# A change to a kernel

A Trainium2 kernel in Tile for eight cores. Each change is traced through the code before it is run; then its result is given, and at the end why.

## The inputs

From the reference program:

~~~python
kernel_name = 'mk_recurrent_d1_jaxref_r8_0770d9'
_drawn_inputs = setup_float32
def setup_float32(seed: int=0):
    np.random.seed(seed)
    _w = jnp.asarray
    def _L0_attn_setup():
        import jax, jax.numpy as jnp
        import numpy as np
        K_FACTOR = 0.5
        key = jax.random.key(0)
        k1, k2, k3, k4 = jax.random.split(key, 4)
        B, S, H, I = (1, 256, 512, 1376)
        x = jax.random.normal(k1, (B, S, H), dtype=jnp.float32)
        w_gate = jax.random.normal(k2, (I, H), dtype=jnp.float32) * 0.02
        w_up = jax.random.normal(k3, (I, H), dtype=jnp.float32) * 0.02
        w_down = jax.random.normal(k4, (H, I), dtype=jnp.float32) * 0.02
        return {'x': x, 'w_gate': w_gate, 'w_up': w_up, 'w_down': w_down}
    _L0_attn_in = _L0_attn_setup()
    def _L0_ffn_setup():
        import jax, jax.numpy as jnp
        import numpy as np
        DIM = 512
        INTER = 128
        E = 16
        GROUPS = 4
        LIM = 2
        K = 2
        SHARED_INTER = 2 * INTER
        SCALE = 1.0
        key = jax.random.key(0)
        ks = jax.random.split(key, 16)
        def n(k, shape, s=0.02):
            return jax.random.normal(k, shape, jnp.float32) * s
        return {'x': jax.random.normal(ks[0], (1, 256, DIM), jnp.float32), 'router_w': n(ks[1], (DIM, E)), 'router_b': n(ks[2], (E,)), 'router_bias': n(ks[3], (E,), 1.0), 'ew1': n(ks[4], (E, DIM, INTER)), 'eb1': n(ks[5], (E, INTER)), 'ew2': n(ks[6], (E, DIM, INTER)), 'eb2': n(ks[7], (E, INTER)), 'ew3': n(ks[8], (E, INTER, DIM)), 'eb3': n(ks[9], (E, DIM)), 'sw1': n(ks[10], (DIM, SHARED_INTER)), 'sb1': n(ks[11], (SHARED_INTER,)), 'sw2': n(ks[12], (DIM, SHARED_INTER)), 'sb2': n(ks[13], (SHARED_INTER,)), 'sw3': n(ks[14], (SHARED_INTER, DIM)), 'sb3': n(ks[15], (DIM,))}
    _L0_ffn_in = _L0_ffn_setup()
    _d = {'L0_attn_x': _L0_attn_in['x'], 'L0_attn_w_gate': _L0_attn_in['w_gate'], 'L0_attn_w_up': _L0_attn_in['w_up'], 'L0_attn_w_down': _L0_attn_in['w_down'], 'L0_ffn_router_w': _L0_ffn_in['router_w'], 'L0_ffn_router_b': _L0_ffn_in['router_b'], 'L0_ffn_router_bias': _L0_ffn_in['router_bias'], 'L0_ffn_ew1': _L0_ffn_in['ew1'], 'L0_ffn_eb1': _L0_ffn_in['eb1'], 'L0_ffn_ew2': _L0_ffn_in['ew2'], 'L0_ffn_eb2': _L0_ffn_in['eb2'], 'L0_ffn_ew3': _L0_ffn_in['ew3'], 'L0_ffn_eb3': _L0_ffn_in['eb3'], 'L0_ffn_sw1': _L0_ffn_in['sw1'], 'L0_ffn_sb1': _L0_ffn_in['sb1'], 'L0_ffn_sw2': _L0_ffn_in['sw2'], 'L0_ffn_sb2': _L0_ffn_in['sb2'], 'L0_ffn_sw3': _L0_ffn_in['sw3'], 'L0_ffn_sb3': _L0_ffn_in['sb3']}
    _x0 = _d['L0_attn_x']
    _d['L0_attn_x'] = jax.random.normal(jax.random.fold_in(jax.random.key(0), 1), (4, 256, 512), dtype=_x0.dtype)
    del _x0
    return _d
def setup_float32(seed=0):
    import zlib
    import numpy as np
    out = dict(_drawn_inputs(seed))
    spreads = {}
    factors = {}
    for name, (base, spread) in spreads.items():
        noise = np.random.default_rng([zlib.crc32(name.encode()), seed]).standard_normal(out[name].shape)
        drawn = base * np.exp(spread * noise) if base else spread * noise
        out[name] = jnp.asarray(drawn.astype(out[name].dtype))
    for name, factor in factors.items():
        out[name] = (out[name] * factor).astype(out[name].dtype)
    return out
def setup_inputs():
    return {k: jnp.asarray(v).astype(jnp.bfloat16) for k, v in setup_float32(0).items()}
~~~

## The kernel

This version passes the check below.

~~~python
import math
from contextlib import ExitStack
from concourse import mybir
import concourse.bass as bass
from concourse.libnrt import PhysicalAddress, get_dma_mask_from_physical, logical_to_physical_core_id
from concourse.masks import make_identity
F32 = mybir.dt.float32
BF = mybir.dt.bfloat16
FP16 = mybir.dt.float16
ACT = mybir.ActivationFunctionType
OP = mybir.AluOpType
AX = mybir.AxisListType
C8 = ("core_a", "core_b", "hbm")
GROUPS8 = [list(range(8))]
N_I = 1376
SL = 172
KEEP = N_I - N_I // 2
ROUNDS = 8
P1, P2, P3 = 0.72, 0.90, 2.0
def input_shard_spec():
    return {
        "L0_attn_x": (("core_a", "core_b"), "hbm", None),
        "L0_attn_w_up": (C8, None),
        "L0_attn_w_down": (C8, None),
        "L0_ffn_ew1": (C8, None, None),
        "L0_ffn_ew2": (C8, None, None),
        "L0_ffn_ew3": (C8, None, None),
        "L0_ffn_eb1": (C8, None),
        "L0_ffn_eb2": (C8, None),
    }
def kernel(tc, ins, outs):
    nc = tc.nc
    ins = {k: v[:] for k, v in ins.items()}
    out = outs[0][:]
    with ExitStack() as ctx:
        sb = ctx.enter_context(tc.sbuf_pool(name="sb", bufs=1))
        ps = ctx.enter_context(tc.psum_pool(name="ps", bufs=8))
        def bank(dt=F32):
            return ps.tile([128, 512 if dt == F32 else 1024], dt, name="bank")
        xA = sb.tile([128, 8, 4, 128], BF, name="xA")
        gD = nc.dram_tensor("gate_rows", [2, 8, 128], BF)
        u = sb.tile([128, 8, SL], BF, name="u")
        wdA = sb.tile([128, 8, 11, 64], BF, name="wdA")
        yrecv = [sb.tile([128, 8, 256], BF, name=f"yrecv{c}") for c in range(2)]
        oA = [sb.tile([128, 8, 256], BF, name=f"oA{c}") for c in range(2)]
        ctx.enter_context(tc.manual_schedule())
        cc = ctx.enter_context(tc.collective(
            replica_groups=GROUPS8, sems=8,
            shared_outs=[xA[:], gD[:], u[:], wdA[:], *(t[:] for t in yrecv), *(t[:] for t in oA)]))
        def send(i, dst, src, **kw):
            cc.remote_dma_broadcast_einops(dst, src, remote_sem=cc.sems[i], **kw)
        def arrive(i, acq):
            cc.wait_inc(cc.sems[i], 16, acquire=[acq])
        x = sb.tile([128, 512], BF, name="x")
        nc.sync.dma_start(out=x[:], in_=ins["L0_attn_x"].rearrange("a p d -> (a p) d"))
        wg = sb.tile([128, 11, 512], BF, name="wg")
        gsrc = ins["L0_attn_w_gate"]
        nc.scalar.dma_start(out=wg[:, 0:4, :], in_=gsrc[0:512].rearrange("(j r) d -> r j d", j=4))
        nc.sync.dma_start(out=wg[:, 4:8, :], in_=gsrc[512:1024].rearrange("(j r) d -> r j d", j=4))
        rw = sb.tile([128, 4, 16], BF, name="rw")
        nc.scalar.dma_start(out=rw[:], in_=ins["L0_ffn_router_w"].rearrange("(p k) e -> p k e", k=4))
        rb = sb.tile([1, 2, 16], BF, name="rb")
        nc.sync.dma_start(out=rb[:, 0, :], in_=ins["L0_ffn_router_b"].rearrange("(o e) -> o e", o=1))
        nc.scalar.dma_start(out=rb[:, 1, :], in_=ins["L0_ffn_router_bias"].rearrange("(o e) -> o e", o=1))
        nc.sync.dma_start(out=wg[:, 8:10, :], in_=gsrc[1024:1280].rearrange("(j r) d -> r j d", j=2))
        nc.scalar.dma_start(out=wg[0:96, 10, :], in_=gsrc[1280:1376])
        wu = sb.tile([86, 2, 512], BF, name="wu")
        nc.sync.dma_start(out=wu[:], in_=ins["L0_attn_w_up"].rearrange("(j r) d -> r j d", j=2))
        warm = sb.tile([128, 512], BF, name="warm")
        nc.vector.memset(warm[:], 0.0)
        nhalf = sb.tile([128, 1], F32, name="nhalf")
        nc.vector.memset(nhalf[:], -0.5)
        ones = sb.tile([1, 128], BF, name="ones")
        nc.vector.memset(ones[:], 1.0)
        tab = sb.tile([1, 1], BF, name="tab")
        nc.scalar.activation(tab[:], warm[0:1, 0:1], ACT.Silu)
        gm8 = sb.tile([128, 8], F32, name="gm8")
        nc.vector.memset(gm8[:], -1e30)
        wdT = sb.tile([128, 11, 64], BF, name="wdT")
        nc.vector.memset(wdT[:, 10, :], 0.0)
        gT = sb.tile([33, 128], BF, name="gT")
        b3 = sb.tile([33, 512], BF, name="b3")
        nc.vector.memset(gT[:], 0.0)
        nc.vector.memset(gT[32:33, :], 1.0)
        nc.vector.memset(b3[:], 0.0)
        ident = sb.tile([128, 128], BF, name="ident")
        make_identity(nc, ident[:])
        wtab = sb.tile([128, ROUNDS], F32, name="wtab")
        for r in range(ROUNDS):
            nc.vector.memset(wtab[:, r:r + 1], 2.0 ** (-r))
        p12 = sb.tile([128, 2], F32, name="p12")
        nc.vector.memset(p12[:, 0:1], P1)
        nc.vector.memset(p12[:, 1:2], P2)
        cmid = sb.tile([128, 3], F32, name="cmid")
        cqtr = sb.tile([128, 3], F32, name="cqtr")
        mids = (P1 / 2, (P1 + P2) / 2, (P2 + P3) / 2)
        qtrs = (P1 / 2, (P2 - P1) / 2, (P3 - P2) / 2)
        for t, vals in ((cmid, mids), (cqtr, qtrs)):
            nc.vector.memset(t[:, 0:1], vals[1] - vals[0])
            nc.vector.memset(t[:, 1:2], vals[2] - vals[1])
            nc.vector.memset(t[:, 2:3], vals[0])
        for t in oA:
            nc.vector.memset(t[:], 0.0)
        cnt3 = sb.tile([128, 3], F32, name="cnt3")
        nc.vector.memset(cnt3[:], 2.0 * N_I)
        wps = bank()
        for i in range(8):
            nc.tensor.matmul(wps[:], lhsT=warm[:, 0:128], rhs=warm[:], start=True, stop=True)
        st = sb.tile([128, 6], F32, name="st")
        nc.vector.bn_stats(st[:], x[:])
        mv = sb.tile([128, 2], F32, name="mv")
        nc.vector.bn_aggr(mv[:], st[:])
        rstd = sb.tile([128, 1], F32, name="rstd")
        ve = sb.tile([128, 1], F32, name="ve")
        nc.vector.tensor_scalar(ve[:], mv[:, 1:2], 1e-5, None, OP.add)
        nc.gpsimd.tensor_tensor(rstd[:], ve[:], nhalf[:], OP.pow)
        xn = sb.tile([128, 512], BF, name="xn")
        nc.vector.tensor_scalar(xn[:], x[:], mv[:, 0:1], rstd[:], OP.subtract, OP.mult)
        wgT = [sb.tile([128, 4, 512], BF, name=f"wgT{q}") for q in range(3)]
        s = sb.tile([128, N_I], FP16, name="s")
        v = sb.tile([128, N_I], FP16, name="v")
        vsum = sb.tile([128, 3], F32, name="vsum")
        gw = [min(512, N_I - 512 * q) for q in range(3)]
        def gate_T(q, k2, eng):
            n = gw[q]
            pt = bank(BF)
            for kk in range(2):
                k = 2 * k2 + kk
                for jj in range((n + 127) // 128):
                    w = min(128, n - 128 * jj)
                    nc.tensor.transpose(pt[:, kk * 512 + jj * 128:kk * 512 + jj * 128 + w],
                                        wg[0:w, 4 * q + jj, k::4], ident[0:w, 0:w])
            dst = wgT[q][:, 2 * k2:2 * k2 + 2, 0:n]
            src = pt[:].rearrange("p (k i) -> p k i", k=2)[:, :, 0:n]
            if eng == "act":
                nc.scalar.copy(dst, src)
            else:
                nc.vector.tensor_copy(dst, src)
        def gate_mm(q):
            n = gw[q]
            pg = bank()
            for k in range(4):
                nc.tensor.matmul(pg[:, 0:n], lhsT=xnT[:, k, :], rhs=wgT[q][:, k, 0:n], start=(k == 0), stop=(k == 3))
            nc.scalar.activation(s[:, 512 * q:512 * q + n], pg[:, 0:n], ACT.Silu)
        def gate_abs(q):
            sl = slice(512 * q, 512 * q + gw[q])
            nc.vector.scalar_tensor_tensor(v[:, sl], s[:, sl], -1.0, s[:, sl], OP.mult, OP.max,
                                           accum_out=vsum[:, q:q + 1])
        gate_T(0, 0, "act")
        xnT = sb.tile([128, 4, 128], BF, name="xnT")
        pt = bank(BF)
        for k in range(4):
            nc.tensor.transpose(pt[:, k * 128:(k + 1) * 128], xn[:, k::4], ident[:])
        nc.vector.tensor_copy(xnT[:].rearrange("p k t -> p (k t)"), pt[:, 0:512])
        send(0, xA[:].rearrange("p c k r -> p c (k r)"), xnT[:].rearrange("p k r -> p (k r)"), repeat="R p f -> S p R f")
        w1 = sb.tile([128, 2, 4, 128], BF, name="w1")
        nc.gpsimd.memset(w1[:, 0, 0, 0:2], 0.0)
        gate_T(0, 1, "dve")
        lg = bank()
        for k in range(4):
            nc.tensor.matmul(lg[:, 0:16], lhsT=xnT[:, k, :], rhs=rw[:, k, :], start=(k == 0), stop=False)
        nc.tensor.matmul(lg[:, 0:16], lhsT=ones[:], rhs=rb[:, 0, :], start=False, stop=True)
        nc.tensor.matmul(lg[:, 16:32], lhsT=ones[:], rhs=rb[:, 1, :], start=True, stop=True)
        gate_T(1, 0, "act")
        nmax = sb.tile([128, 1], F32, name="nmax")
        nc.vector.tensor_reduce(nmax[:], lg[:, 0:16], AX.X, OP.max, negate=True)
        rbias = sb.tile([128, 16], F32, name="rbias")
        nc.vector.tensor_copy(rbias[:], lg[:, 16:32])
        nc.vector.tensor_scalar(nmax[:], nmax[:], 0.5, None, OP.mult)
        th = sb.tile([128, 16], F32, name="th")
        nc.scalar.activation(th[:], lg[:, 0:16], ACT.Tanh, bias=nmax[:], scale=0.5)
        gate_T(1, 1, "dve")
        den = sb.tile([128, 16], F32, name="den")
        nc.vector.tensor_scalar(den[:], th[:], -1.0, 1.0, OP.mult, OP.add)
        rden = sb.tile([128, 16], F32, name="rden")
        nc.vector.reciprocal(rden[:], den[:])
        gate_mm(0)
        gate_T(2, 0, "dve")
        ex = sb.tile([128, 16], F32, name="ex")
        esum = sb.tile([128, 1], F32, name="esum")
        nc.vector.scalar_tensor_tensor(ex[:], th[:], 1.0, rden[:], OP.add, OP.mult, accum_out=esum[:])
        gate_T(2, 1, "act")
        wuT = sb.tile([128, 4, SL], BF, name="wuT")
        for j in range(2):
            pt = bank(BF)
            for k in range(4):
                nc.tensor.transpose(pt[:, k * 86:(k + 1) * 86], wu[:, j, k::4], ident[0:86, 0:86])
            nc.scalar.copy(wuT[:, :, j * 86:(j + 1) * 86], pt[:, 0:344].rearrange("p (k r) -> p k r", k=4))
        gate_abs(0)
        rsum = sb.tile([128, 1], F32, name="rsum")
        nc.vector.reciprocal(rsum[:], esum[:])
        sc = sb.tile([128, 16], F32, name="sc")
        nc.vector.scalar_tensor_tensor(sc[:], ex[:], rsum[:], rbias[:], OP.mult, OP.add)
        nc.vector.tensor_reduce(gm8[:, 0:4], sc[:].rearrange("p (g e) -> p g e", g=4), AX.X, OP.max)
        gate_mm(1)
        gate_abs(1)
        m8 = sb.tile([128, 8], F32, name="m8")
        nc.vector.max(m8[:], gm8[:])
        pen = sb.tile([128, 4], F32, name="pen")
        nc.vector.tensor_scalar(pen[:], gm8[:, 0:4], m8[:, 1:2], None, OP.is_ge)
        gate_mm(2)
        gate_abs(2)
        nc.vector.tensor_scalar(pen[:], pen[:], 1.0, 1e30, OP.subtract, OP.mult)
        w2 = sb.tile([128, 2, 4, 128], BF, name="w2")
        w3 = sb.tile([128, 2, 512], BF, name="w3")
        wd = sb.tile([64, N_I], BF, name="wd")
        brow = sb.tile([8, 128], BF, name="brow")
        sw1 = sb.tile([128, 4, 256], BF, name="sw1")
        sw2 = sb.tile([128, 4, 256], BF, name="sw2")
        sw3 = sb.tile([128, 2, 512], BF, name="sw3")
        grep = sb.tile([128, 2, 1024], BF, name="grep")
        nc.sync.dma_start(out=w1[:], in_=ins["L0_ffn_ew1"].rearrange("e (p k) n -> p e (k n)", k=4))
        nc.sync.dma_start(out=w2[:], in_=ins["L0_ffn_ew2"].rearrange("e (p k) n -> p e (k n)", k=4))
        nc.sync.dma_start(out=brow[0:2, :], in_=ins["L0_ffn_eb1"])
        nc.sync.dma_start(out=brow[2:4, :], in_=ins["L0_ffn_eb2"])
        nc.sync.dma_start(out=brow[4:6, :], in_=ins["L0_ffn_sb1"].rearrange("(j n) -> j n", j=2))
        nc.sync.dma_start(out=brow[6:8, :], in_=ins["L0_ffn_sb2"].rearrange("(j n) -> j n", j=2))
        nc.sync.dma_start(out=w3[:], in_=ins["L0_ffn_ew3"].rearrange("e p n -> p e n"))
        nc.sync.dma_start(out=wd[:], in_=ins["L0_attn_w_down"])
        mean = sb.tile([128, 1], F32, name="mean")
        vm = sb.tile([128, 3], F32, name="vm")
        nc.vector.tensor_scalar(vm[:], vsum[:], 1.0 / N_I, None, OP.mult, OP.add, accum_out=mean[:])
        msk = sb.tile([128, 16], F32, name="msk")
        nc.vector.tensor_tensor(msk[:].rearrange("p (g e) -> p g e", g=4), sc[:].rearrange("p (g e) -> p g e", g=4),
                                pen[:].unsqueeze(2).to_broadcast([128, 4, 4]), OP.add)
        t12 = sb.tile([128, 2], F32, name="t12")
        nc.vector.tensor_scalar(t12[:], p12[:], mean[:], None, OP.mult)
        e8 = sb.tile([128, 8], F32, name="e8")
        nc.vector.max(e8[:], msk[:])
        junk = sb.tile([128, N_I], FP16, name="junk")
        gate = sb.tile([128, 16], BF, name="gate")
        for i in range(2):
            nc.vector.tensor_scalar(junk[:], v[:], t12[:, i:i + 1], None, OP.is_ge, OP.add, accum_out=cnt3[:, i:i + 1])
            if i == 0:
                nc.vector.scalar_tensor_tensor(gate[:], msk[:], e8[:, 1:2], sc[:], OP.is_ge, OP.mult)
        um = sb.tile([128, 3], F32, name="um")
        nc.vector.tensor_scalar(um[:], cnt3[:], KEEP - 0.5, mean[:], OP.is_ge, OP.mult)
        thr = sb.tile([128, 1], F32, name="thr")
        qt = sb.tile([128, 1], F32, name="qt")
        ju = sb.tile([128, 3], F32, name="ju")
        ju2 = sb.tile([128, 3], F32, name="ju2")
        nc.vector.scalar_tensor_tensor(ju[:], um[:], 1.0, cmid[:], OP.mult, OP.mult, accum_out=thr[:])
        nc.vector.scalar_tensor_tensor(ju2[:], um[:], 1.0, cqtr[:], OP.mult, OP.mult, accum_out=qt[:])
        wd_r = sb.tile([128, ROUNDS], F32, name="wd_r")
        cnt = sb.tile([128, 1], F32, name="cnt")
        stp = sb.tile([128, 1], F32, name="stp")
        def bisect(r):
            nc.vector.tensor_scalar(junk[:], v[:], thr[:], None, OP.is_ge, OP.add, accum_out=cnt[:])
            if r == 0:
                nc.vector.tensor_scalar(wd_r[:], wtab[:], qt[:], None, OP.mult)
            last = r == ROUNDS - 1
            nc.vector.tensor_scalar(stp[:], cnt[:], KEEP - 0.5, 1.0 if last else 0.5, OP.is_ge, OP.subtract)
            nc.vector.scalar_tensor_tensor(thr[:], stp[:], wd_r[:, r:r + 1], thr[:], OP.mult, OP.add)
        arrive(0, xA[:])
        usend = sb.tile([128, 8, SL], BF, name="usend")
        def up(t2):
            pu = bank()
            for tt in range(2):
                for k in range(4):
                    nc.tensor.matmul(pu[:, tt * SL:(tt + 1) * SL], lhsT=xA[:, 2 * t2 + tt, k, :], rhs=wuT[:, k, :],
                                     start=(k == 0), stop=(k == 3))
            nc.scalar.copy(usend[:, 2 * t2:2 * t2 + 2, :].rearrange("p a f -> p (a f)"), pu[:, 0:344])
        for t2 in range(4):
            up(t2)
        pt = bank(BF)
        nc.tensor.transpose(pt[0:16, 0:128], gate[:], ident[:])
        nc.scalar.copy(gT[0:16, :], pt[0:16, 0:128])
        send(2, u[:], usend[:], rearrange="R p S f -> S p R f")
        send(1, gD[:], gT[0:16, :], rearrange="R (S e) t -> S e R t")
        nc.gpsimd.memset(sw1[:, 0, 0:2], 0.0)
        arrive(1, gD[:])
        nc.sync.dma_start(out=grep[:].rearrange("p e t -> p (e t)"),
                          in_=gD[:].rearrange("e r t -> (e r t)").rearrange("(o f) -> o f", o=1).to_broadcast([128, 2048]))
        nc.sync.dma_start(out=sw1[:], in_=ins["L0_ffn_sw1"].rearrange("(p k) n -> p k n", k=4))
        nc.sync.dma_start(out=sw2[:], in_=ins["L0_ffn_sw2"].rearrange("(p k) n -> p k n", k=4))
        nc.sync.dma_start(out=sw3[:], in_=ins["L0_ffn_sw3"].rearrange("(j p) n -> p j n", j=2))
        nc.sync.dma_start(out=b3[0:16, :], in_=ins["L0_ffn_eb3"])
        nc.sync.dma_start(out=b3[32:33, :], in_=ins["L0_ffn_sb3"].rearrange("(o e) -> o e", o=1))
        p = sb.tile([128, N_I], BF, name="p")
        uf = u[:].rearrange("p c f -> p (c f)")
        bT = sb.tile([128, 8], F32, name="bT")
        pt = bank(BF)
        nc.tensor.transpose(pt[:, 0:8], brow[:], ident[0:8, 0:8])
        nc.scalar.copy(bT[:], pt[:, 0:8])
        h = sb.tile([128, 2, 8, 128], BF, name="h")
        ysend = [sb.tile([128, 8, 256], BF, name=f"ysend{c}") for c in range(2)]
        sas = {}
        def hid(hf, e):
            sa = sb.tile([128, 512], BF, name=f"sa{hf}{e}")
            sbb = sb.tile([128, 512], BF, name=f"sbb{hf}{e}")
            for w, dst, fn, b in ((w1, sa, ACT.Silu, 0), (w2, sbb, ACT.Identity, 2)):
                pa = bank()
                for k in range(4):
                    nc.tensor.matmul(pa[:], lhsT=w[:, e, k, :], rhs=xA[:, 4 * hf:4 * hf + 4, k, :],
                                     start=(k == 0), stop=(k == 3))
                nc.scalar.activation(dst[:], pa[:], fn, bias=bT[:, b + e:b + e + 1])
            sas[hf, e] = sa, sbb
        def hmul(hf, e, eng):
            sa, sbb = sas[hf, e]
            eng.tensor_tensor(sa[:], sa[:], sbb[:], OP.mult)
        def hgate(hf, e, eng):
            sa, _ = sas[hf, e]
            eng.tensor_tensor(h[:, e, 4 * hf:4 * hf + 4, :].rearrange("p c t -> p (c t)"), sa[:],
                                    grep[:, e, 512 * hf:512 * hf + 512], OP.mult)
        def yout(c, t2):
            py = bank()
            for tt in range(2):
                for e in range(2):
                    nc.tensor.matmul(py[:, 256 * tt:256 * tt + 256], lhsT=h[:, e, 2 * t2 + tt, :],
                                     rhs=w3[:, e, 256 * c:256 * c + 256], start=(e == 0), stop=(e == 1))
            nc.scalar.copy(ysend[c][:, 2 * t2:2 * t2 + 2, :].rearrange("p t f -> p (t f)"), py[:])
        def pmul(lo, hi):
            nc.gpsimd.tensor_tensor(p[:, lo:hi], s[:, lo:hi], uf[:, lo:hi], OP.mult)
        hid(0, 0)
        hmul(0, 0, nc.gpsimd)
        hid(0, 1)
        arrive(2, u[:])
        hgate(0, 0, nc.gpsimd)
        hmul(0, 1, nc.gpsimd)
        hgate(0, 1, nc.gpsimd)
        for r in range(5):
            bisect(r)
        pt = bank(BF)
        for j in range(11):
            w = min(128, N_I - 128 * j)
            nc.tensor.transpose(pt[0:w, j * 64:(j + 1) * 64], wd[:, 128 * j:128 * j + w], ident[0:64, 0:64])
        nc.scalar.copy(wdT[:, 0:10, :].rearrange("p j h -> p (j h)"), pt[:, 0:640])
        nc.scalar.copy(wdT[0:96, 10, :], pt[0:96, 640:704])
        send(3, wdA[:].rearrange("p c k r -> p c (k r)"), wdT[:].rearrange("p k r -> p (k r)"), repeat="R p f -> S p R f")
        hid(1, 0)
        hmul(1, 0, nc.gpsimd)
        pmul(0, N_I)
        hgate(1, 0, nc.vector)
        hid(1, 1)
        bisect(5)
        hmul(1, 1, nc.vector)
        hgate(1, 1, nc.vector)
        for c in range(2):
            for t2 in range(2):
                yout(c, t2)
        pa = bank()
        for m, w in enumerate((sw1, sw2)):
            for j in range(2):
                q = 2 * m + j
                for k in range(4):
                    nc.tensor.matmul(pa[:, q * 128:(q + 1) * 128], lhsT=w[:, k, j * 128:(j + 1) * 128],
                                     rhs=xnT[:, k, :], start=(k == 0), stop=(k == 3))
        hs = sb.tile([128, 4, 128], BF, name="hs")
        for j in range(2):
            nc.scalar.activation(hs[:, j, :], pa[:, j * 128:(j + 1) * 128], ACT.Silu, bias=bT[:, 4 + j:5 + j])
        for j in range(2):
            nc.scalar.activation(hs[:, 2 + j, :], pa[:, (2 + j) * 128:(3 + j) * 128], ACT.Identity,
                                 bias=bT[:, 6 + j:7 + j])
        nc.gpsimd.tensor_tensor(hs[:, 0:2, :], hs[:, 0:2, :], hs[:, 2:4, :], OP.mult)
        for c in range(2):
            for t2 in range(2, 4):
                yout(c, t2)
            send(4 + c, yrecv[c][:], ysend[c][:], rearrange="R p S f -> S p R f")
        bisect(6)
        bisect(7)
        hm = sb.tile([128, N_I], BF, name="hm")
        hT = sb.tile([128, 11, 128], BF, name="hT")
        tiles = [[(j, min(128, N_I - 128 * j)) for j in js] for js in ((0, 1), (2, 3, 4), (5, 6, 7), (8, 9, 10))]
        for tl in tiles:
            lo, hi = 128 * tl[0][0], 128 * tl[-1][0] + tl[-1][1]
            nc.vector.scalar_tensor_tensor(hm[:, lo:hi], v[:, lo:hi], thr[:], p[:, lo:hi], OP.is_ge, OP.mult)
        arrive(3, wdA[:])
        yo = [bank() for c in range(2)]
        po = [bank() for c in range(2)]
        for c in range(2):
            cs = slice(256 * c, 256 * c + 256)
            nc.tensor.matmul(yo[c][:, 0:256], lhsT=gT[:], rhs=b3[:, cs], start=True, stop=False)
            for j in range(2):
                nc.tensor.matmul(yo[c][:, 0:256], lhsT=hs[:, j, :], rhs=sw3[:, j, cs], start=False, stop=False)
        def hT_chunk(q):
            pt = bank(BF)
            for jj, (j, w) in enumerate(tiles[q]):
                nc.tensor.transpose(pt[0:w, jj * 128:(jj + 1) * 128], hm[:, 128 * j:128 * j + w], ident[:])
            full = [j for j, w in tiles[q] if w == 128]
            nc.scalar.copy(hT[:, full[0]:full[-1] + 1, :].rearrange("p j t -> p (j t)"), pt[:, 0:len(full) * 128])
            if len(full) < len(tiles[q]):
                nc.scalar.copy(hT[0:96, 10, :], pt[0:96, len(full) * 128:(len(full) + 1) * 128])
        def down(c, q):
            for j, w in tiles[q]:
                nc.tensor.matmul(po[c][:, 0:256], lhsT=hT[0:w, j, :], rhs=wdA[0:w, 4 * c:4 * c + 4, j, :],
                                 start=(j == 0), stop=(j == 10))
        ys = [[sb.tile([128, n, 256], BF, name=f"ys{c}{n}") for n in (4, 2, 1)] for c in range(2)]
        g = [sb.tile([128, 256], F32, name=f"g{c}") for c in range(2)]
        o1 = [sb.tile([128, 256], F32, name=f"o1{c}") for c in range(2)]
        def ysum(c):
            arrive(4 + c, yrecv[c][:])
            src = yrecv[c]
            for dst, n in zip(ys[c], (4, 2, 1)):
                nc.vector.tensor_tensor(dst[:], src[:, 0:n, :], src[:, n:2 * n, :], OP.add)
                src = dst
        def fin(c):
            cs = slice(256 * c, 256 * c + 256)
            nc.tensor.matmul(yo[c][:, 0:256], lhsT=ident[:], rhs=ys[c][2][:, 0, :], start=False, stop=True)
            nc.scalar.activation(g[c][:], yo[c][:, 0:256], ACT.Silu)
            nc.vector.tensor_tensor(o1[c][:], po[c][:, 0:256], g[c][:], OP.mult)
            nc.vector.tensor_tensor(oA[c][:, 0, :], o1[c][:], x[:, cs], OP.add)
        hT_chunk(0)
        hT_chunk(1)
        ysum(0)
        ysum(1)
        down(0, 0)
        hT_chunk(2)
        down(0, 1)
        hT_chunk(3)
        down(0, 2)
        down(0, 3)
        fin(0)
        for q in range(4):
            down(1, q)
        fin(1)
        for arm in tc.SwitchCoreId([mybir.EngineType.Pool], n=128):
            rank = arm.logical % 8
            def phys(r):
                return logical_to_physical_core_id(arm.logical - rank + r, arm.node_id_4)
            root = PhysicalAddress.from_phys(phys(0), node_id=arm.node_id_4)
            for c in range(2):
                if rank:
                    cc.remote_dma(oA[c][:, rank, :], oA[c][:, 0, :], remote_sem=cc.sems[6 + c], pid=root.pnc,
                                  routing_id=root.rid, dma_engine_mask=get_dma_mask_from_physical(phys(rank), phys(0)))
                else:
                    inc = sum(bin(get_dma_mask_from_physical(phys(r), phys(0))).count("1") for r in range(1, 8))
                    cc.wait_inc(cc.sems[6 + c], inc, acquire=[oA[c][:]])
        for c in range(2):
            nc.sync.dma_start(out=out.rearrange("a (b p) d -> p (a b) d", p=128)[:, :, 256 * c:256 * c + 256], in_=oA[c][:])
~~~

## The check

Each version is built for the chip and then run in the instruction-level simulator with its race detector on. The run must end, and the outputs must be finite and agree with the reference within bounds. A version can fail by a data race, a semaphore race, a deadlock, NaN or inf, wrong values, a read of memory that it has not written, or a refusal by the build. The simulator fills memory that was never written with NaN and refuses most reads of bytes that still belong to an earlier tile. Tile gives a tile its slot at its first write; tiles of one tag take their slots in the order in which the code first writes them, while other ready work may be reordered; a deadlock over slots is found when the kernel is built. The race detector takes semaphore waits and drains, with what follows from them, as order. Queue order serves between TensorE's matmuls and transposes, except in the row-tile case below; on another engine it does not order a compute instruction's write after an earlier compute instruction's read, whatever the distance. It also counts as data races, when nothing orders them, two engines on one PSUM bank and 32-partition quadrant, reads included; two matmuls from different row tiles of one tiling mode into one bank and quadrant; and two Pool instructions in which different Q7 cores both read or both write the same 16 partitions, the cores being counted from each operand's start partition. A wait on an engine's compute instruction covers its earlier compute instructions. Most reads of SBUF or PSUM bytes last written under another tensor's name are refused, padding included.

## Change 1, to the kernel above

~~~diff
--- before.py
+++ after.py
@@ -99,8 +99,6 @@
             nc.vector.memset(t[:, 0:1], vals[1] - vals[0])
             nc.vector.memset(t[:, 1:2], vals[2] - vals[1])
             nc.vector.memset(t[:, 2:3], vals[0])
-        for t in oA:
-            nc.vector.memset(t[:], 0.0)
         cnt3 = sb.tile([128, 3], F32, name="cnt3")
         nc.vector.memset(cnt3[:], 2.0 * N_I)
         wps = bank()
@@ -114,6 +112,8 @@
         ve = sb.tile([128, 1], F32, name="ve")
         nc.vector.tensor_scalar(ve[:], mv[:, 1:2], 1e-5, None, OP.add)
         nc.gpsimd.tensor_tensor(rstd[:], ve[:], nhalf[:], OP.pow)
+        for t in oA:
+            nc.gpsimd.memset(t[:], 0.0)
         xn = sb.tile([128, 512], BF, name="xn")
         nc.vector.tensor_scalar(xn[:], x[:], mv[:, 0:1], rstd[:], OP.subtract, OP.mult)
         wgT = [sb.tile([128, 4, 512], BF, name=f"wgT{q}") for q in range(3)]
@@ -229,10 +229,9 @@
         nc.vector.max(e8[:], msk[:])
         junk = sb.tile([128, N_I], FP16, name="junk")
         gate = sb.tile([128, 16], BF, name="gate")
+        nc.vector.scalar_tensor_tensor(gate[:], msk[:], e8[:, 1:2], sc[:], OP.is_ge, OP.mult)
         for i in range(2):
             nc.vector.tensor_scalar(junk[:], v[:], t12[:, i:i + 1], None, OP.is_ge, OP.add, accum_out=cnt3[:, i:i + 1])
-            if i == 0:
-                nc.vector.scalar_tensor_tensor(gate[:], msk[:], e8[:, 1:2], sc[:], OP.is_ge, OP.mult)
         um = sb.tile([128, 3], F32, name="um")
         nc.vector.tensor_scalar(um[:], cnt3[:], KEEP - 0.5, mean[:], OP.is_ge, OP.mult)
         thr = sb.tile([128, 1], F32, name="thr")
@@ -260,13 +259,17 @@
                     nc.tensor.matmul(pu[:, tt * SL:(tt + 1) * SL], lhsT=xA[:, 2 * t2 + tt, k, :], rhs=wuT[:, k, :],
                                      start=(k == 0), stop=(k == 3))
             nc.scalar.copy(usend[:, 2 * t2:2 * t2 + 2, :].rearrange("p a f -> p (a f)"), pu[:, 0:344])
-        for t2 in range(4):
+        for t2 in range(3):
             up(t2)
+        bT = sb.tile([128, 8], F32, name="bT")
         pt = bank(BF)
+        nc.tensor.transpose(pt[:, 128:136], brow[:], ident[0:8, 0:8])
         nc.tensor.transpose(pt[0:16, 0:128], gate[:], ident[:])
         nc.scalar.copy(gT[0:16, :], pt[0:16, 0:128])
+        send(1, gD[:], gT[0:16, :], rearrange="R (S e) t -> S e R t")
+        up(3)
+        nc.scalar.copy(bT[:], pt[:, 128:136])
         send(2, u[:], usend[:], rearrange="R p S f -> S p R f")
-        send(1, gD[:], gT[0:16, :], rearrange="R (S e) t -> S e R t")
         nc.gpsimd.memset(sw1[:, 0, 0:2], 0.0)
         arrive(1, gD[:])
         nc.sync.dma_start(out=grep[:].rearrange("p e t -> p (e t)"),
@@ -278,10 +281,6 @@
         nc.sync.dma_start(out=b3[32:33, :], in_=ins["L0_ffn_sb3"].rearrange("(o e) -> o e", o=1))
         p = sb.tile([128, N_I], BF, name="p")
         uf = u[:].rearrange("p c f -> p (c f)")
-        bT = sb.tile([128, 8], F32, name="bT")
-        pt = bank(BF)
-        nc.tensor.transpose(pt[:, 0:8], brow[:], ident[0:8, 0:8])
-        nc.scalar.copy(bT[:], pt[:, 0:8])
         h = sb.tile([128, 2, 8, 128], BF, name="h")
         ysend = [sb.tile([128, 8, 256], BF, name=f"ysend{c}") for c in range(2)]
         sas = {}
@@ -315,6 +314,7 @@
         hmul(0, 0, nc.gpsimd)
         hid(0, 1)
         arrive(2, u[:])
+        pmul(0, 512)
         hgate(0, 0, nc.gpsimd)
         hmul(0, 1, nc.gpsimd)
         hgate(0, 1, nc.gpsimd)
@@ -329,7 +329,7 @@
         send(3, wdA[:].rearrange("p c k r -> p c (k r)"), wdT[:].rearrange("p k r -> p (k r)"), repeat="R p f -> S p R f")
         hid(1, 0)
         hmul(1, 0, nc.gpsimd)
-        pmul(0, N_I)
+        pmul(512, N_I)
         hgate(1, 0, nc.vector)
         hid(1, 1)
         bisect(5)
@@ -363,7 +363,8 @@
         tiles = [[(j, min(128, N_I - 128 * j)) for j in js] for js in ((0, 1), (2, 3, 4), (5, 6, 7), (8, 9, 10))]
         for tl in tiles:
             lo, hi = 128 * tl[0][0], 128 * tl[-1][0] + tl[-1][1]
-            nc.vector.scalar_tensor_tensor(hm[:, lo:hi], v[:, lo:hi], thr[:], p[:, lo:hi], OP.is_ge, OP.mult)
+            eng = nc.gpsimd if hi == N_I else nc.vector
+            eng.scalar_tensor_tensor(hm[:, lo:hi], v[:, lo:hi], thr[:], p[:, lo:hi], OP.is_ge, OP.mult)
         arrive(3, wdA[:])
         yo = [bank() for c in range(2)]
         po = [bank() for c in range(2)]
@@ -384,18 +385,19 @@
             for j, w in tiles[q]:
                 nc.tensor.matmul(po[c][:, 0:256], lhsT=hT[0:w, j, :], rhs=wdA[0:w, 4 * c:4 * c + 4, j, :],
                                  start=(j == 0), stop=(j == 10))
-        ys = [[sb.tile([128, n, 256], BF, name=f"ys{c}{n}") for n in (4, 2, 1)] for c in range(2)]
+        ys = [[sb.tile([128, n, 256], BF, name=f"ys{c}{n}") for n in (4, 2)] for c in range(2)]
         g = [sb.tile([128, 256], F32, name=f"g{c}") for c in range(2)]
         o1 = [sb.tile([128, 256], F32, name=f"o1{c}") for c in range(2)]
         def ysum(c):
             arrive(4 + c, yrecv[c][:])
             src = yrecv[c]
-            for dst, n in zip(ys[c], (4, 2, 1)):
+            for dst, n in zip(ys[c], (4, 2)):
                 nc.vector.tensor_tensor(dst[:], src[:, 0:n, :], src[:, n:2 * n, :], OP.add)
                 src = dst
         def fin(c):
             cs = slice(256 * c, 256 * c + 256)
-            nc.tensor.matmul(yo[c][:, 0:256], lhsT=ident[:], rhs=ys[c][2][:, 0, :], start=False, stop=True)
+            for r in range(2):
+                nc.tensor.matmul(yo[c][:, 0:256], lhsT=ident[:], rhs=ys[c][1][:, r, :], start=False, stop=(r == 1))
             nc.scalar.activation(g[c][:], yo[c][:, 0:256], ACT.Silu)
             nc.vector.tensor_tensor(o1[c][:], po[c][:, 0:256], g[c][:], OP.mult)
             nc.vector.tensor_tensor(oA[c][:, 0, :], o1[c][:], x[:, cs], OP.add)
~~~

### Trace

1. The hunks in order.
 - (a) The `oA` memsets move from the Vector queue to the Pool queue, after the `rstd` pow.
 - (b) The `gate` op moves ahead of the two-trip count loop.
 - (c) `up(3)` moves behind the gate transpose and `send(1)`. The `brow` transpose now shares the gate's bank, at columns 128:136, and the `bT` copy follows `up(3)`. The two sends swap: sem 1 with `gD`, sem 2 with `u`.
 - (d) The old `bT` block is removed.
 - (e) `pmul` is split at 512, with the first part behind `arrive(2, u[:])`.
 - (f) The last `hm` slice goes to Pool.
 - (g) `ys` loses its third level, and `fin` adds two slices by matmul instead.

2. Hunk (a), local accesses. `nc.gpsimd.memset(t[:], 0.0)` covers all of [128, 8, 256] BF in SBUF, which Pool may write. The next local access is the Vector write `oA[c][:, 0, :]` in `fin`, a cross-engine write after write on a tracked tile. Tile places that semaphore. No local access comes between.

3. Hunk (a), remote accesses. Ranks 1 to 7 write `oA[c][:, rank, :]` on rank 0. Formerly the memsets sat on Vector, ahead of the `xnT` copy that `send(0)` waits for, so that send covered them. Now the memset follows the pow on Pool, so the `rstd` wait does not cover it. Can a peer's write reach the root before its memset ends?
 - A peer sends `oA[c]` after its `fin(c)`, whose matmul reads `ys[c][1]`, which follows `arrive(4 + c, ...)`.
 - That wait needs the full 16, to which the root's own `send(4 + c)` contributes.
 - The root's send reads `ysend[c]`, copied by ScalarE out of `py`, whose matmuls read `h`.
 - `h[:, 0, 0:4]` and `h[:, 1, 0:4]` were written by Pool in `hgate(0, 0, nc.gpsimd)` and `hgate(0, 1, nc.gpsimd)`, far behind the memset.
 - A wait on an engine's compute instruction covers its earlier compute instructions, so TensorE's wait on those covers the memset.
 The chain holds for c = 0 and c = 1. The order is lost at `send(0)` and regained at `hgate` at the latest, in time.

4. Hunk (b). `gate` reads `msk`, `e8[:, 1:2]` and `sc`. `nc.vector.max(e8[:], msk[:])` stands above the new place, and `msk` and `sc` earlier still. The loop writes only `junk` and `cnt3[:, 0:2]`. The values are the same.

5. Hunk (c), the shared bank. `pt` is a BF bank of 1024 columns. The first transpose writes [128, 8] at columns 128 to 135 from `brow` [8, 128]; the second writes [16, 128] at columns 0 to 127.
 - The Trainium skill says that a 2-byte transpose writes pairs as whole words: 8 and 128 are even counts, and byte offsets 256 and 0 are word aligned. The two ranges are disjoint.
 - It also clears the bank's written bits, but nothing accumulates here.
 - Do TensorE and ScalarE meet in the bank? Both transposes precede both copies. The `gT` copy waits for the second transpose, which covers the first. `up(3)` writes its own `bank()`, and two live tiles never share one.
 - Both operands start at partition 0, so the row tiles do not differ in position.

6. Slots for (c). With `bufs=8`, `pt` stays live across one further allocation, `pu` of `up(3)`. Its last reader, the `bT` copy, comes directly after that trip's copy on ScalarE and waits for nothing later. The tile eight allocations on has only earlier readers to wait for, and one allocation fewer is made in all. No cycle forms.

7. First writes and reads in (c). All eight `brow` rows come from four sync DMAs, 0:2, 2:4, 4:6 and 6:8, written above this place. The sync queue ahead of them holds the `w1` load, which needs the Pool memset behind `send(0)`; that needs `xnT`. None depends on the moved transpose, so TensorE waits and then proceeds. The first `bT` reader is `hid(0, 0)`, after the copy. The removed block was the sole other writer.

8. Sends in (c). `send(1)` reads `gT[0:16, :]` after its copy. `send(2)` reads `usend` after trips 0, 1, 2 and then `up(3)`, which writes `usend[:, 6:8, :]`; all eight blocks are written. Each send has its own semaphore, and each `arrive` still waits for 16. Could the swap block a core? Both sends still precede `arrive(1, gD[:])` on every core, and neither needs sem 1 or 2. No wait is left without its increments.

9. Hunk (e). `pmul(0, 512)` reads `s` (all three `gate_mm` calls done) and `uf[:, 0:512]` after `arrive(2, u[:])`. `pmul(512, N_I)` writes 512 to 1375, so the ranges meet without a gap. Pool neighbours start at partition 0, so each Q7 core stays on its own 16 partitions. `hgate(0, 0)` needs `grep`, which comes from the earlier `arrive(1)`; the added `pmul` delays it.

10. Hunk (f). The `hi` values are 256, 640, 1024 and 1376; only the last equals `N_I`, so Pool takes 1024:1376. The operands `v` FP16, `thr` F32 [128, 1], `p` and `hm` BF are all in SBUF, so the bar on PSUM does not apply. Is `scalar_tensor_tensor` allowed on Pool? The Trainium skill does not say. The printed code uses `pow` and `mult` through `tensor_tensor` there, which does not settle this form, so a build risk stays open. On order: `thr` comes from `bisect(7)` on Vector, a cross-engine wait; `p` from Pool, a tracked tile that Tile orders too. `send(4)` and `send(5)` stand ahead of it, so peers do not depend on it for them. The reader `hT_chunk(3)` transposes `hm` columns 1024, 1152 and 1280 (w = 96), all written.

11. Hunk (g). For each c the loop makes yrecv 0:4 + 4:8 into [128, 4, 256], then 0:2 + 2:4 into [128, 2, 256]. `ys[c][1]` is that second tile. `fin` adds r = 0 with stop False and r = 1 with stop True into `yo[c]`, whose group began with `start=True` on the bias matmul. `po[c]` is another bank, so its starts clear nothing here. The sum of eight shares is complete and loses one BF rounding. `g` reads after the second matmul.

12. Weighing: no race, missing increment, unwritten read or numeric change was found. The riskiest new order is the Pool memset of `oA` against peers' writes, closed by `hgate(0, 1, nc.gpsimd)` feeding `yout` and `send(4 + c)`. The remaining doubt is whether the build takes the Pool `scalar_tensor_tensor`; no printed line refuses it. The forecast is a pass.

Verdict before the run: it passes the check (chance of passing: 79 in 100).

### Result

The version was refused by the build.

~~~text
ValueError: I-616: Engine Pool is invalid for TensorScalarPtr instruction. Must be DVE. A scalar_tensor_tensor runs only on the Vector engine (DVE), and the compiler refuses the program. Use nc.vector.scalar_tensor_tensor
~~~

## Trying a fix

Steps 10 and 12 left open this build risk. The message's Pool `TensorScalarPtr` is the `hm` slice 1024:1376, where `hi == N_I` selects `nc.gpsimd`; the other three slices use Vector. That selection is the fault, so all four return there. Every other Pool compute call is `memset` or `tensor_tensor`.

~~~diff
--- before.py
+++ after.py
@@ -364,6 +364,5 @@
         for tl in tiles:
             lo, hi = 128 * tl[0][0], 128 * tl[-1][0] + tl[-1][1]
-            eng = nc.gpsimd if hi == N_I else nc.vector
-            eng.scalar_tensor_tensor(hm[:, lo:hi], v[:, lo:hi], thr[:], p[:, lo:hi], OP.is_ge, OP.mult)
+            nc.vector.scalar_tensor_tensor(hm[:, lo:hi], v[:, lo:hi], thr[:], p[:, lo:hi], OP.is_ge, OP.mult)
         arrive(3, wdA[:])
         yo = [bank() for c in range(2)]
~~~

All four slices now use the form that the passing kernel built, with the same values and no new tile. The refusal stopped the build, so the other hunks are still untested. The Pool memset of `oA` stays ahead of `hgate`, on which the root's sends 4 and 5 depend, and the two transposes precede both copies from their bank. Both orders hold on recount, so a hidden second fault is unlikely. Chance of passing: 90 in 100.

The patched version passed the check.

The run confirms that the refused instruction was the only fault the check found; no hunk was tested alone, and the patched version was not run on a chip. The patch cures the fault and gives up hunk (f). A Vector mask followed by a Pool `tensor_tensor` multiply could keep part of it there, unrun. "Every other Pool compute call" holds for the printed calls only; `make_identity` may issue others unseen.

## Why change 1 failed

The build's rule, given by the message, goes by the instruction form: a `scalar_tensor_tensor` runs only on the Vector engine. Shapes, dtypes and memory do not enter into it. Before the change all four slices were issued through `nc.vector.scalar_tensor_tensor`, which is what protected the line. The result is still `(v >= thr) * p`.

On a chip. The build refuses this version, so no program exists and nothing reaches a chip.

The trace in hindsight. Step 10 asked the deciding question, "Is `scalar_tensor_tensor` allowed on Pool?", checked that the operands lie in SBUF, and stopped at "a build risk stays open". Step 12 went wrong: it forecast a pass because "no printed line refuses it", so an unsettled engine rule was counted as permission.

The printed code gave a warning short of proof: every `scalar_tensor_tensor` in the first kernel is on `nc.vector`. Change 1 was the first to put this form, with the per-partition operand `thr[:]`, on Pool.

The trace named no second fault, and the patched version, which keeps hunks (a) to (e) and (g), passed. Step 12 also says that no numeric change was found, though step 11 itself finds one BF rounding fewer; that slip has no part in the refusal.

To carry over. When a change moves an instruction to another engine, check that this instruction form is legal on that engine, apart from whether its operands' memory is; `scalar_tensor_tensor` is refused on Pool.
